# A change to a kernel

A Trainium2 kernel in raw Bass. Each change is traced through the code before it is run; then its result is given, and at the end why.

## The inputs

From the reference program:

~~~python
kernel_name = 'mk_recurrent_d1_jaxref_r8_f075e5'
~~~

The reference program's inputs, by name, type and shape:

~~~text
L0_attn_x: float32 [2, 1024, 128]
L0_attn_W_in: float32 [384, 128]
L0_attn_conv_w: float32 [192, 4]
L0_attn_conv_b: float32 [192]
L0_attn_W_gates: float32 [384, 192]
L0_attn_b_gates: float32 [384]
L0_attn_forget_base: float32 [192]
L0_attn_W_out: float32 [128, 192]
L0_ffn_Wqkv: float32 [6, 128, 3072]
L0_ffn_q_scale: float32 [6, 64]
L0_ffn_k_scale: float32 [6, 64]
L0_ffn_Wo: float32 [6, 1024, 128]
L0_ffn_ln_g: float32 [6, 128]
L0_ffn_ln_b: float32 [6, 128]
L0_ffn_W1: float32 [6, 128, 682]
L0_ffn_b1: float32 [6, 682]
L0_ffn_W2: float32 [6, 341, 128]
L0_ffn_b2: float32 [6, 128]
~~~

## The kernel

This version passes the check below. Parts that the changes do not touch are left out, as marked.

~~~python
# ... lines 1 to 5 stand in the diff
F32 = mybir.dt.float32
I32 = mybir.dt.int32
ALU = mybir.AluOpType
ACT = mybir.ActivationFunctionType
AX = mybir.AxisListType
P = 128
B, SEQ, DIM = 2, 1024, 128
TILES = SEQ // P
HIDDEN, CONV_K = 192, 4
HID_LO, HID_HI = P, HIDDEN - P
DEPTH, HEADS, DH, WINDOW = 6, 16, 64, 32
INNER = HEADS * DH
HP = HEADS // 2
FF = int(DIM * 4 * 2 / 3)
FF_CHUNKS = [(c, min(P, FF - c)) for c in range(0, FF, P)]
QK_SCALE = 8.0
MASKED = -1e30
LN_EPS = 1e-5
NORM_FLOOR_SQ = 1e-24
STEPS = DEPTH * TILES
LOOP = 6
DRAIN = 5
# ... lines 28 to 33 stand in the diff
    order = []
    for b in range(B):
        if valid(i):
            order += [("qkv", b, 0), ("qkv", b, 1)]
        if b == 0 and valid(i - 3):
            order += ["centre"]
        if valid(i):
            order += [("qkv", b, 2), ("qkv", b, 3)]
# ... lines 42 to 73 left out
def build(nc, a):
    with ExitStack() as ctx:
        def sb(name, shape, dt=F32):
            return ctx.enter_context(nc.sbuf_tensor(name, shape, dt))
        def sem(name):
            return ctx.enter_context(nc.semaphore(name))
        x = sb("x", [P, B, 1 + SEQ])
        xmid = sb("xmid", [P, B, 1 + SEQ])
        branch = sb("branch", [P, B, SEQ])
# ... lines 83 to 98 stand in the diff
        lnv = sb("lnv", [P, NT])
        rstd = sb("rstd", [P, NT])
        nw = sb("nw", [P, NT])
        ve = sb("ve", [P, NT])
        w_in = sb("w_in", [P, 2 * HIDDEN])
        wg_lo = sb("wg_lo", [P, 2 * HIDDEN])
        wg_hi = sb("wg_hi", [P, 2 * HIDDEN])
        wo_lo = sb("wo_lo", [P, DIM])
        wo_hi = sb("wo_hi", [P, DIM])
        par = sb("par", [P, 2, 8])
# ... lines 109 to 119 stand in the diff
        s_st, s_ve, s_ln, s_y0, s_nw, s_xn = sem("r_stats"), sem("r_var"), sem("r_lnv"), sem("r_rstd0"), sem("r_newton"), sem("r_xn")
        s_tr, s_xT = sem("r_transposed"), sem("r_xT")
        s_sp, s_spe = sem("r_softplus"), sem("r_softplus_exp")
        s_pe = sem("r_phase_done")
        s_xh, s_conv, s_f, s_i, s_al, s_a2, s_be, s_g = (sem("r_xh"), sem("r_conv"), sem("r_forget"), sem("r_input"),
# ... lines 125 to 138 stand in the diff
                sp.dma_start(wg_lo[:, :], a["w_gates_t"][0:HID_LO, :]).then_inc(s_w, 16)
                sp.dma_start(wg_hi[0:HID_HI, :], a["w_gates_t"][HID_LO:HIDDEN, :]).then_inc(s_w, 16)
                sp.dma_start(wg_hi[HID_HI:P, :], a["w_gates_t"][HID_LO:HIDDEN, :]).then_inc(s_w, 16)
                sp.dma_start(wo_lo[:, :], a["w_out_t"][0:HID_LO, :]).then_inc(s_w, 16)
# ... lines 143 to 160 stand in the diff
                    v.bn_aggr(mv[:, t, :], stats[:, t, :]).then_inc(s_st, 1)
                dve.wait_ge(s_st, 2 * NT)
                v.tensor_scalar(ve[:, :], mv[:, :, 1], LN_EPS, None, ALU.add).then_inc(s_ve, 1)
                dve.wait_ge(s_y0, 1)
                v.tensor_tensor(nw[:, :], rstd[:, :], rstd[:, :], ALU.mult).then_inc(s_nw, 1)
                dve.wait_ge(s_nw, 1)
                v.tensor_tensor(nw[:, :], nw[:, :], ve[:, :], ALU.mult).then_inc(s_nw, 1)
                dve.wait_ge(s_nw, 2)
                v.tensor_scalar(nw[:, :], nw[:, :], -0.5, 1.5, ALU.mult, ALU.add).then_inc(s_nw, 1)
                dve.wait_ge(s_nw, 3)
                v.tensor_tensor(rstd[:, :], rstd[:, :], nw[:, :], ALU.mult).then_inc(s_nw, 1)
                dve.wait_ge(s_nw, 4)
                for t in range(NT):
                    v.tensor_scalar(xt[:, t, :], xt[:, t, :], mv[:, t, 0:1], rstd[:, t:t + 1],
                                    ALU.subtract, ALU.mult).then_inc(s_xn, 1)
                dve.wait_ge(s_w, 8 * 16)
# ... lines 177 to 189 left out
                link(v.tensor_tensor(tmp[3][:, :, :], tmp[3][:, :, :], e[:, :, :], ALU.mult))
                link(v.tensor_tensor(tmp[4][:, :, :], tmp[3][:, :, :], tmp[3][:, :, :], ALU.mult))
                link(v.tensor_scalar(tmp[5][:, :, :], tmp[4][:, :, :], 1.0 / 17, 1.0 / 15, ALU.mult, ALU.add))
                for k in (13, 11, 9, 7, 5, 3, 1):
                    link(v.tensor_tensor(tmp[5][:, :, :], tmp[5][:, :, :], tmp[4][:, :, :], ALU.mult))
                    link(v.tensor_scalar(tmp[5][:, :, :], tmp[5][:, :, :], 1.0 / k, None, ALU.add))
                link(v.tensor_tensor(tmp[5][:, :, :], tmp[5][:, :, :], tmp[3][:, :, :], ALU.mult))
                link(v.tensor_scalar(tmp[6][:, :, :], fb, 0.0, None, ALU.max))
# ... lines 198 to 209 stand in the diff
                        if k == 0:
# ... lines 211 to 242 stand in the diff
                s = nc.scalar
                act.wait_ge(s_ve, 1)
                act.wait_ge(s_set, 4)
# ... lines 246 to 322 stand in the diff
        def sem(name):
# ... lines 324 to 343 stand in the diff
        sq = per_stream("sq", [P, 2 * INNER])
        ss, rinv, newt = (per_stream(n, [P, 2 * HEADS + B]) for n in ("ss", "rinv", "newt"))
# ... lines 346 to 358 stand in the diff
        ps_qn = [ctx.enter_context(nc.psum_tensor(f"ps_qn{i}", [P, COLS], F32)) for i in range(2)]
        ps_tr = [ctx.enter_context(nc.psum_tensor(f"ps_tr{i}", [P, COLS], F32)) for i in range(2)]
        ps_s = ctx.enter_context(nc.psum_tensor("ps_s", [P, HP, 2, 2 * WINDOW], F32))
# ... lines 362 to 370 stand in the diff
        def streams(name):
            return [sem(f"{name}{b}") for b in range(B)]
        tab_ready = sem("tab_ready")
        xs_ready, ss_sum, ss_ready, newton = map(streams, ("xs_ready", "ss_sum", "ss_ready", "newton"))
        rotated, added, qk_ready = map(streams, ("rotated", "added", "qk_ready"))
        v_carried, v_moved = map(streams, ("v_carried", "v_moved"))
        k_carried = streams("k_carried")
        s_full, s_read = sem("scores_filled"), sem("scores_read")
        max_ready, shifted, exp_ready, sum_ready, rec_ready, probs_ready = map(streams, (
            "max_ready", "shifted", "exp_ready", "sum_ready", "rec_ready", "probs_ready"))
        fx_ready, diag_ready, fxn_ready, gel_ready = map(sem, (
# ... lines 382 to 385 left out
        def cols(step, lead):
# ... lines 387 to 389 left out
        def wait_prev(eng, semaphore, value, step):
            if not (isinstance(step, int) and step == 0):
                eng.wait_ge(semaphore, value)
# ... lines 393 to 399 left out
        def steps(eng, half):
            for i in range(LOOP):
                half(i, 0)
                half(i, 1)
            with eng.Fori(LOOP, STEPS) as i:
                half(i, 0)
                half(i, 1)
            for i in range(STEPS, STEPS + DRAIN):
                half(i, 0)
                half(i, 1)
# ... lines 410 to 443 stand in the diff
                        return
                    if isinstance(j, int) and j == 0:
                        sp.wait_ge(cleared, 1)
                    else:
                        wait_fill(sp, pv_full, pv_order, i, ("pv", b, 1))
                    sp.dma_start(v_back[b][0:WINDOW, :], v_own[b][P - WINDOW:P, :]).then_inc(v_carried[b], 16)
                    wait_fill(sp, qn_done, qn_order, j, ("qkv", b, 5))
                    sp.dma_start(v_back[b][WINDOW:P, :], v_new[b][0:P - WINDOW, :]).then_inc(v_moved[b], 16)
                    sp.wait_ge(v_carried[b], (j + 1) * 16)
                    sp.dma_start(v_own[b][:, :], v_new[b][:, :]).then_inc(v_moved[b], 16)
# ... lines 454 to 465 stand in the diff
                    for b in range(B):
                        move_v(i, b)
                    for b in range(B):
# ... lines 469 to 493 stand in the diff
                            for b in range(B):
                                move_v(t, b)
                    elif l < DEPTH:
                        with sp.Fori(5, TILES - 1) as t:
                            for b in range(B):
                                move_v(i + t, b)
                    move_v(i + TILES - 1, 0)
# ... lines 501 to 505 left out
            def _(pe):
                mm, tr = nc.tensor.matmul, nc.tensor.transpose
# ... lines 508 to 513 left out
                def qkv(i, b, chunks):
# ... lines 515 to 518 left out
                    pe.wait_ge(wqkv_in[chunks[0] // 2], (layer_of(i) + 1) * 16)
# ... lines 520 to 583 left out
                def out_projection(i, b):
# ... lines 585 to 589 left out
                    if valid(j):
                        pe.wait_ge(wo_in, (layer_of(j) + 1) * 16)
# ... lines 592 to 596 left out
                    if b == 0 and valid(m):
                        pe.wait_ge(w2_in, (layer_of(m) + 1) * 32)
# ... lines 599 to 608 left out
                def ffn_broadcast(i):
# ... lines 610 to 614 left out
                    mm(ps_pv[bank][:, DOWN], ones[:, :], flat(diag), start=True, stop=True).then_inc(pv_full[bank], 1)
                def ffn_centre(i):
# ... lines 617 to 621 left out
                    mm(ps_qn[bank][:, 0:B * P], centre_w[:, :], flat(fx), start=True, stop=True).then_inc(qn_full[bank], 1)
                def ffn_up(i, c):
# ... lines 624 to 626 left out
                    if c == 0:
                        pe.wait_ge(w1_in, (layer_of(m) + 1) * 32)
# ... lines 629 to 634 left out
                def half(i, b):
# ... lines 636 to 657 left out
                pe.wait_ge(cleared, 1)
                pe.wait_ge(centre_ready, 1)
                steps(pe, half)
            @block.scalar
            def _(act):
# ... lines 663 to 679 left out
                def evac_qkv(i, b, chunks):
                    if not valid(i):
                        return
                    for c in chunks:
                        bank, n = fill(qn_order, i, ("qkv", b, c))
                        act.wait_ge(qn_full[bank], n)
                        if c < 4:
# ... lines 687 to 691 left out
                            f(sq[b][:, c * COLS:(c + 1) * COLS], ps_qn[bank][:, :], ACT.Square).then_inc(qn_done[bank], 1)
                        else:
                            if c == 4:
                                wait_prev(act, v_moved[b], i * 32, i)
                            f(v_new[b][:, (c - 4) * COLS:(c - 3) * COLS], ps_qn[bank][:, :], ACT.Copy).then_inc(qn_done[bank], 1)
# ... lines 697 to 746 left out
                def ffn_gelu(i, c):
# ... lines 748 to 755 left out
                    f(hid[0:w, c, :, :].rearrange("p b t -> p (b t)"), ps_qn[bank][0:w, B * P:2 * B * P], ACT.Gelu,
                      bias=b1[0:w, len(FF_CHUNKS) + c:len(FF_CHUNKS) + c + 1], scale=1.0).then_inc(gel_ready, 1)
                def half(i, b):
# ... lines 759 to 778 left out
            def _(dve):
# ... lines 780 to 787 left out
                def square_sums(s, b):
# ... lines 789 to 793 left out
                    v.tensor_reduce(ss[b][:, 0:2 * HEADS], sq[b][:, :].rearrange("p (h d) -> p h d", d=DH),
                                    AX.X, ALU.add).then_inc(ss_sum[b], 1)
# ... lines 796 to 801 left out
                def sine(s, b, k):
# ... lines 803 to 809 left out
                    for c in (2 * k, 2 * k + 1):
                        wait_fill(dve, qn_done, qn_order, s, ("qkv", b, c))
                    part = slice(k * INNER, (k + 1) * INNER)
                    swapped = qk[b][:, part].rearrange("p (h s d) -> p h s d", s=2, d=DH // 2)[:, :, ::-1, :]
                    v.tensor_tensor(t2[:, part].rearrange("p (h s d) -> p h s d", s=2, d=DH // 2), swapped,
                                    tab[:, 2 * k + 1:2 * k + 2, :].rearrange("p o (s d) -> p o s d", s=2)
                                    .broadcast_to([P, HEADS, 2, DH // 2]), ALU.mult).then_inc(rotated[b], 1)
                def cosine(s, b, k):
# ... lines 818 to 821 left out
                    v.tensor_tensor(src, src, tab[:, 2 * k:2 * k + 1, :].broadcast_to([P, HEADS, DH]),
                                    ALU.mult).then_inc(rotated[b], 1)
                def inverse_root(s, b, n, k):
                    lo = 0 if valid(s) else 2 * HEADS
                    hi = 2 * HEADS + B if b == 0 and valid(n) else 2 * HEADS
# ... lines 827 to 848 left out
                def carry_k(i, b):
# ... lines 850 to 853 left out
                    v.tensor_tensor(kT[b][:, :, 0:WINDOW], kT[b][:, :, P:P + WINDOW],
                                    first[:, at(j), :].broadcast_to([P, HP, WINDOW]), ALU.mult).then_inc(k_carried[b], 1)
                def masked(j, b):
# ... lines 857 to 861 left out
                    v.tensor_tensor(flat, ps_s[:, :, :, :].rearrange("p m u k -> p m (u k)"),
                                    mask[:, at(j), :].broadcast_to([P, HP, P]), ALU.add).then_inc(s_read, 1)
# ... lines 864 to 869 left out
                def row_sums(j, b):
# ... lines 871 to 873 left out
                    v.tensor_reduce(rsum[b][:, :], pr[b][:, :, :, :].rearrange("p m u k -> p (m u) k"), AX.X,
                                    ALU.add).then_inc(sum_ready[b], 1)
                def row_recips(j, b):
                    if not valid(j):
                        return
                    dve.wait_ge(sum_ready[b], j + 1)
# ... lines 880 to 885 left out
                def take_out0(i):
# ... lines 887 to 897 left out
                    if valid(m):
                        dve.wait_ge(b2_in, (layer_of(m) + 1) * 16)
# ... lines 900 to 903 left out
                def take_out1(i):
# ... lines 905 to 916 left out
                    if valid(m):
                        dve.wait_ge(pv_done[bank], k)
                        dve.wait_ge(gb_in, (layer_of(m) + 1) * 16)
                        v.tensor_scalar(fxn[:, :, :], fxn[:, :, :], ln_gb[:, SM_G:SM_G + 1], ln_gb[:, SM_B:SM_B + 1],
                                        ALU.mult, ALU.add).then_inc(fxn_ready, 1)
                def ffn_shift(i):
# ... lines 923 to 930 left out
                    v.tensor_copy(fx[64:P, :, :], xmid[64:P, :, cols(n, 0)]).then_inc(fx_ready, 1)
# ... lines 932 to 942 left out
                def ffn_gate(i, c):
# ... lines 944 to 950 left out
                    v.scalar_tensor_tensor(gel, ps_qn[bank][0:w, 0:B * P], b1[0:w, c:c + 1], gel,
                                           ALU.add, ALU.mult).then_inc(qn_done[bank], 1)
# ... lines 953 to 998 left out
                    root(4)
                    ffn_gate(i, 1)
                    root(*range(5, NEWTON))
                    ffn_diag(i)
                    ffn_gate(i, 2)
                def half(i, b):
                    if b:
# ... lines 1006 to 1022 stand in the diff
                wait_fill(dve, pv_done, pv_order, STEPS + DRAIN - 1, ("out", 0))
            @block.gpsimd
            def _(pool):
                g = nc.gpsimd
                def tables(i):
                    if not valid(i):
                        return
                    wait_prev(pool, rotated[1], 4 * i, i)
                    g.tensor_tensor(tab[:, :, :].rearrange("p k d -> p (k d)").unsqueeze(1),
                                    rot[:, at(i), :], scales[:, bass.ds(layer_of(i), 1), :],
                                    ALU.mult).then_inc(tab_ready, 1)
                def add(s, b, k):
# ... lines 1035 to 1039 left out
                    part = slice(k * INNER, (k + 1) * INNER)
                    g.tensor_tensor(qkr[b][:, part], qk[b][:, part], t2[:, part], ALU.add).then_inc(added[b], 1)
                def scale(s, b, k):
# ... lines 1043 to 1047 left out
                    part = qkr[b][:, k * INNER:(k + 1) * INNER].rearrange("p (h d) -> p h d", d=DH)
                    g.tensor_tensor(part, part, rinv[b][:, k * HEADS:(k + 1) * HEADS].unsqueeze(2)
                                    .broadcast_to([P, HEADS, DH]), ALU.mult).then_inc(qk_ready[b], 1)
# ... lines 1051 to 1057 left out
                def scale_probs(j, b):
# ... lines 1059 to 1062 left out
                    g.tensor_tensor(rows, rows, rrec[b][:, :].unsqueeze(2).broadcast_to([P, 2 * HP, 2 * WINDOW]),
                                    ALU.mult).then_inc(probs_ready[b], 1)
                def half(i, b):
# ... lines 1066 to 1074 left out
                pool.wait_ge(consts, 64)
                steps(pool, half)
def combine(nc, a, x, branch, ident):
    with ExitStack() as ctx:
        def sem(name):
            return ctx.enter_context(nc.semaphore(name))
        NT = B * TILES
        sig = ctx.enter_context(nc.sbuf_tensor("sig", [P, B, SEQ], F32))
        xin = ctx.enter_context(nc.sbuf_tensor("xin", [P, NT, DIM], F32))
        out = ctx.enter_context(nc.sbuf_tensor("outs", [P, NT, DIM], F32))
# ... lines 1085 to 1121 stand in the diff
def rotary_constants():
    f = np.float32
    half = np.arange(0, DH, 2, dtype=f)
    inv_freq = (f(1.0) / np.power(f(10000.0), half / f(DH))).astype(f)
    t = np.arange(SEQ, dtype=f)
    freqs = (t[:, None] * inv_freq[None, :]).astype(f)
    base = ((half + f(0.4 * DH)) / f(1.4 * DH)).astype(f)
    power = ((t - f(SEQ // 2)) / f(WINDOW // 2)).astype(f)
    scale = np.power(base[None, :], power[:, None]).astype(f)
# ... lines 1131 to 1142 left out
    for par in range(2):
# ... lines 1144 to 1148 left out
def kernel(L0_attn_x, L0_attn_W_in, L0_attn_conv_w, L0_attn_conv_b, L0_attn_W_gates, L0_attn_b_gates,
# ... lines 1150 to 1160 left out
    scales = np.concatenate([qs, qs[:, swap], ks, ks[:, swap]], 1).reshape(-1)
    small = np.zeros((DEPTH, P, SMALL), np.float32)
    small[:, :, SM_G], small[:, :, SM_B], small[:, :, SM_B2] = np.asarray(L0_ffn_ln_g), np.asarray(L0_ffn_ln_b), np.asarray(L0_ffn_b2)
    b1 = np.asarray(L0_ffn_b1)
# ... lines 1165 to 1167 left out
    first = np.ones((P, TILES, WINDOW), np.float32)
# ... lines 1169 to 1181 left out
~~~

## The check

Each version is built for the chip and then run in the instruction-level simulator with its race detector on. The run must end, and the outputs must be finite and agree with the reference within bounds. A version can fail by a data race, a semaphore race, a deadlock, NaN or inf, wrong values, a read of memory that it has not written, or a refusal by the build. The simulator fills memory that was never written with NaN and refuses most reads of bytes that still belong to an earlier tile.

## Change 1, to the kernel above

~~~diff
--- before.py
+++ after.py
@@ -1,5 +1,6 @@
 import math
 from contextlib import ExitStack
+from types import SimpleNamespace
 import numpy as np
 import concourse.bass as bass
 from concourse import mybir
@@ -28,6 +29,8 @@
 COLS = 512
 SM_G, SM_B, SM_B2, SM_VAL, SM_GATE = 0, 1, 2, 3, 6
 SMALL = 9
+def valid(step):
+    return not isinstance(step, int) or 0 <= step < STEPS
 def valid(step):
     return not isinstance(step, int) or 0 <= step < STEPS
 def qn_order(i):
@@ -83,16 +86,19 @@
         ident = sb("ident", [P, P])
         eps_col = sb("eps_col", [P, 1])
         s_const = sem("const_loaded")
-        recurrent_branch(nc, a, x, branch, ident, eps_col, s_const)
-        layers(nc, a, x, xmid, ident)
+        w = layer_tiles(nc, ctx, a, xmid)
+        recurrent_branch(nc, a, x, branch, ident, eps_col, s_const, w)
+        layers(nc, a, x, xmid, ident, w)
         combine(nc, a, x, branch, ident)
-def recurrent_branch(nc, a, x, branch, ident, eps_col, s_const):
+def recurrent_branch(nc, a, x, branch, ident, eps_col, s_const, w):
     with ExitStack() as ctx:
         def sb(name, shape, dt=F32):
             return ctx.enter_context(nc.sbuf_tensor(name, shape, dt))
         def sem(name):
             return ctx.enter_context(nc.semaphore(name))
         NT = B * TILES
+        X_PARTS = 4
+        PART = NT // X_PARTS
         xt = sb("xt", [P, NT, DIM])
         stats = sb("stats", [P, NT, 6])
         mv = sb("mv", [P, NT, 2])
@@ -109,11 +115,12 @@
         c8 = sb("c8", [P, 2, 1])
         one_col = sb("one_col", [P, 1])
         tmp = [sb(f"sp{i}", [P, 2, 1]) for i in range(8)]
+        GROUPS = (0, 2, 1)
         xh = sb("xh", [P, 3, CONV_K - 1 + SEQ])
         y = sb("y", [P, 3, SEQ])
         alpha = sb("alpha", [P, 3, SEQ])
         sig_in = sb("sig_in", [P, 3, SEQ])
-        beta = sb("beta", [P, 3, SEQ])
+        drive = sb("drive", [P, 3, SEQ])
         gate = sb("gate", [P, 3, SEQ])
         ps = ctx.enter_context(nc.psum_tensor("ps_rec", [P, 8, COLS], F32))
         s_x, s_w, s_set = sem("r_x"), sem("r_w"), sem("r_set")
@@ -125,14 +132,19 @@
                                                          sem("r_alpha"), sem("r_alpha_sq"), sem("r_beta"), sem("r_gate"))
         s_dr, s_h = sem("r_drive"), sem("r_h")
         s_out = sem("r_branch")
+        XH, GATE, FORGET, INPUT, OUT = range(5)
         def bank(g, half):
             return 2 * g + half
-        def proj(pe, lhs_of, first):
-            pass
+        def both(g):
+            return ps[:, 2 * g:2 * g + 2, :].rearrange("p a b -> p (a b)")
+        def phase_group(phase, g):
+            return 2 * phase + (1 if g == 0 else 2)
         with nc.Block() as block:
             @block.sync
             def _(sp):
-                sp.dma_start(xt[:, :, :], a["x"].rearrange("b (t p) d -> p (b t) d", p=P)).then_inc(s_x, 16)
+                xin = a["x"].rearrange("b (t p) d -> p (b t) d", p=P)
+                for q in range(X_PARTS):
+                    sp.dma_start(xt[:, q * PART:(q + 1) * PART, :], xin[:, q * PART:(q + 1) * PART, :]).then_inc(s_x, 16)
                 sp.dma_start(ident[:, :], a["ident"]).then_inc(s_const, 16)
                 sp.dma_start(w_in[:, :], a["w_in_t"]).then_inc(s_w, 16)
                 sp.dma_start(par[:, :, :], a["rec_par"]).then_inc(s_w, 16)
@@ -143,18 +155,25 @@
                 sp.dma_start(wo_hi[0:HID_HI, :], a["w_out_t"][HID_LO:HIDDEN, :]).then_inc(s_w, 16)
                 sp.dma_start(wo_hi[HID_HI:P, :], a["w_out_t"][HID_LO:HIDDEN, :]).then_inc(s_w, 16)
                 sp.wait_ge(s_w, 8 * 16)
-                sp.wait_ge(s_const, 16)
+                sp.dma_start(w.rot[:, :, :], a["rot"]).then_inc(w.consts, 16)
+                sp.dma_start(w.scales[:, :, :].rearrange("p l d -> p (l d)"), a["scales"].partition_broadcast(P)).then_inc(w.consts, 16)
+                sp.dma_start(w.mask[:, :, :], a["mask"]).then_inc(w.consts, 16)
+                sp.dma_start(w.first[:, :, :], a["first"]).then_inc(w.consts, 16)
+                w.load_first(sp)
             @block.gpsimd
             def _(pool):
                 nc.gpsimd.memset(eps_col[:, :], LN_EPS).then_inc(s_set, 1)
                 nc.gpsimd.memset(one_col[:, :], 1e-6).then_inc(s_set, 1)
                 nc.gpsimd.memset(xh[:, :, 0:CONV_K - 1], 0.0).then_inc(s_set, 1)
                 nc.gpsimd.memset(x[:, :, 0:1], 0.0).then_inc(s_set, 1)
+                w.clear(nc.gpsimd)
+                pool.wait_ge(s_const, 16)
+                nc.gpsimd.tensor_scalar(w.centre_w[:, :], ident[:, :], -1.0 / DIM, None, ALU.add).then_inc(w.centre_ready, 1)
             @block.vector
             def _(dve):
                 v = nc.vector
-                dve.wait_ge(s_x, 16)
                 for t in range(NT):
+                    dve.wait_ge(s_x, 16 * (t // PART + 1))
                     v.bn_stats(stats[:, t, :], xt[:, t, :]).then_inc(s_st, 1)
                 dve.wait_ge(s_st, NT)
                 for t in range(NT):
@@ -198,12 +217,8 @@
                 link(v.tensor_scalar(tmp[5][:, :, :], tmp[5][:, :, :], 2.0, None, ALU.mult))
                 link(v.tensor_tensor(tmp[6][:, :, :], tmp[6][:, :, :], tmp[5][:, :, :], ALU.add))
                 link(v.tensor_scalar(c8[:, :, :], tmp[6][:, :, :], -8.0, None, ALU.mult))
-                for t in range(0, NT, 4):
-                    dve.wait_ge(s_tr, t // 4 + 1)
-                    v.tensor_copy(x[:, t // TILES, 1 + (t % TILES) * P:1 + (t % TILES + 4) * P],
-                                  ps[:, t // 4, :]).then_inc(s_xT, 1)
-                for g in range(3):
-                    dve.wait_ge(s_xh, g + 1)
+                for q, g in enumerate(GROUPS):
+                    dve.wait_ge(s_xh, q + 1)
                     pg = g // 2
                     for k in range(CONV_K):
                         src = xh[:, g, k:k + SEQ]
@@ -211,32 +226,31 @@
                             v.tensor_scalar(y[:, g, :], src, par[:, pg, 0:1], par[:, pg, 4:5],
                                             ALU.mult, ALU.add).then_inc(s_conv, 1)
                         else:
-                            dve.wait_ge(s_conv, CONV_K * g + k)
+                            dve.wait_ge(s_conv, CONV_K * q + k)
                             v.scalar_tensor_tensor(y[:, g, :], src, par[:, pg, k:k + 1], y[:, g, :],
                                                    ALU.mult, ALU.add).then_inc(s_conv, 1)
-                for g in range(3):
-                    dve.wait_ge(s_al, g + 1)
-                    v.tensor_tensor(beta[:, g, :], alpha[:, g, :], alpha[:, g, :], ALU.mult).then_inc(s_a2, 1)
-                    dve.wait_ge(s_a2, 2 * g + 1)
-                    v.tensor_scalar(beta[:, g, :], beta[:, g, :], -1.0, 1.0, ALU.mult, ALU.add).then_inc(s_a2, 1)
-                for g in range(3):
-                    dve.wait_ge(s_i, g + 1)
-                    v.tensor_tensor(y[:, g, :], y[:, g, :], sig_in[:, g, :], ALU.mult).then_inc(s_dr, 1)
-                for g in range(3):
-                    dve.wait_ge(s_be, g + 1)
-                    dve.wait_ge(s_dr, 3 + g)
-                    v.tensor_tensor(y[:, g, :], y[:, g, :], beta[:, g, :], ALU.mult).then_inc(s_dr, 1)
-                for g in range(3):
-                    dve.wait_ge(s_dr, 4 + g)
-                    v.tensor_tensor_scan(sig_in[:, g, :], alpha[:, g, :], y[:, g, :], 0.0,
+                dve.wait_ge(s_conv, 3 * CONV_K)
+                for q, g in enumerate(GROUPS):
+                    dve.wait_ge(s_al, q + 1)
+                    v.tensor_tensor(drive[:, g, :], alpha[:, g, :], alpha[:, g, :], ALU.mult).then_inc(s_a2, 1)
+                    dve.wait_ge(s_a2, 2 * q + 1)
+                    v.tensor_scalar(drive[:, g, :], drive[:, g, :], -1.0, 1.0, ALU.mult, ALU.add).then_inc(s_a2, 1)
+                for q, g in enumerate(GROUPS):
+                    dve.wait_ge(s_be, q + 1)
+                    v.tensor_tensor(drive[:, g, :], drive[:, g, :], y[:, g, :], ALU.mult).then_inc(s_dr, 1)
+                for q, g in enumerate(GROUPS):
+                    dve.wait_ge(s_i, q + 1)
+                    dve.wait_ge(s_dr, 3 if q == 0 else 3 + q)
+                    v.tensor_tensor(drive[:, g, :], drive[:, g, :], sig_in[:, g, :], ALU.mult).then_inc(s_dr, 1)
+                    dve.wait_ge(s_dr, 4 + q)
+                    v.tensor_tensor_scan(sig_in[:, g, :], alpha[:, g, :], drive[:, g, :], 0.0,
                                          ALU.mult, ALU.add).then_inc(s_h, 1)
-                for g in range(3):
-                    dve.wait_ge(s_h, 3 + g)
-                    dve.wait_ge(s_g, g + 1)
+                    dve.wait_ge(s_h, 2 * q + 1)
+                    dve.wait_ge(s_g, q + 1)
                     v.tensor_tensor(gate[:, g, :], gate[:, g, :], sig_in[:, g, :], ALU.mult).then_inc(s_h, 1)
-                for q in range(4):
-                    dve.wait_ge(s_pe, 5)
-                    v.tensor_copy(branch[:, q // 2, (q % 2) * COLS:(q % 2 + 1) * COLS], ps[:, q, :]).then_inc(s_out, 1)
+                for half in range(2):
+                    dve.wait_ge(s_pe, 2 * OUT + 1)
+                    v.tensor_copy(branch[:, 0, half * COLS:(half + 1) * COLS], ps[:, half, :]).then_inc(s_out, 1)
                 dve.wait_ge(s_out, 4)
             @block.scalar
             def _(act):
@@ -246,77 +260,153 @@
                 s.activation(lnv[:, :], ve[:, :], ACT.Ln).then_inc(s_ln, 1)
                 act.wait_ge(s_ln, 1)
                 s.activation(rstd[:, :], lnv[:, :], ACT.Exp, scale=-0.5).then_inc(s_y0, 1)
+                for t in range(0, NT, 4):
+                    act.wait_ge(s_tr, t // 4 + 1)
+                    s.activation(x[:, t // TILES, 1 + (t % TILES) * P:1 + (t % TILES + 4) * P], ps[:, t // 4, :],
+                                 ACT.Copy).then_inc(s_xT, 1)
                 act.wait_ge(s_sp, 2)
                 s.activation(tmp[1][:, :, :], tmp[0][:, :, :], ACT.Exp, scale=-1.0).then_inc(s_spe, 1)
-                act.wait_ge(s_pe, 1)
-                for g in range(3):
-                    s.activation(xh[:, g, CONV_K - 1:CONV_K - 1 + SEQ],
-                                 ps[:, 2 * g:2 * g + 2, :].rearrange("p a b -> p (a b)"), ACT.Copy).then_inc(s_xh, 1)
-                act.wait_ge(s_pe, 2)
-                for g in range(3):
-                    s.activation(alpha[:, g, :], ps[:, 2 * g:2 * g + 2, :].rearrange("p a b -> p (a b)"), ACT.Sigmoid,
-                                 bias=par[:, g // 2, 5:6], scale=1.0).then_inc(s_f, 1)
-                act.wait_ge(s_pe, 3)
-                for g in range(3):
-                    s.activation(sig_in[:, g, :], ps[:, 2 * g:2 * g + 2, :].rearrange("p a b -> p (a b)"), ACT.Sigmoid,
-                                 bias=par[:, g // 2, 6:7], scale=1.0).then_inc(s_i, 1)
+                for g in GROUPS:
+                    act.wait_ge(s_pe, phase_group(XH, g))
+                    s.activation(xh[:, g, CONV_K - 1:CONV_K - 1 + SEQ], both(g), ACT.Copy).then_inc(s_xh, 1)
+                for g in GROUPS:
+                    act.wait_ge(s_pe, phase_group(GATE, g))
+                    s.activation(gate[:, g, :], both(g), ACT.Gelu).then_inc(s_g, 1)
+                for g in GROUPS:
+                    act.wait_ge(s_pe, phase_group(FORGET, g))
+                    s.activation(alpha[:, g, :], both(g), ACT.Sigmoid, bias=par[:, g // 2, 5:6], scale=1.0).then_inc(s_f, 1)
                 act.wait_ge(s_sp, 26)
-                for g in range(3):
-                    act.wait_ge(s_f, g + 1)
+                for q, g in enumerate(GROUPS):
+                    act.wait_ge(s_f, q + 1)
                     s.activation(alpha[:, g, :], alpha[:, g, :], ACT.Exp, scale=c8[:, g // 2, :]).then_inc(s_al, 1)
-                for g in range(3):
-                    act.wait_ge(s_a2, 2 * g + 2)
-                    s.activation(beta[:, g, :], beta[:, g, :], ACT.Sqrt, bias=one_col[:, :], scale=1.0).then_inc(s_be, 1)
-                act.wait_ge(s_pe, 4)
-                for g in range(3):
-                    s.activation(gate[:, g, :], ps[:, 2 * g:2 * g + 2, :].rearrange("p a b -> p (a b)"),
-                                 ACT.Gelu).then_inc(s_g, 1)
+                for q, g in enumerate(GROUPS):
+                    act.wait_ge(s_a2, 2 * q + 2)
+                    s.activation(drive[:, g, :], drive[:, g, :], ACT.Sqrt, bias=one_col[:, :], scale=1.0).then_inc(s_be, 1)
+                for g in GROUPS:
+                    act.wait_ge(s_pe, phase_group(INPUT, g))
+                    s.activation(sig_in[:, g, :], both(g), ACT.Sigmoid, bias=par[:, g // 2, 6:7], scale=1.0).then_inc(s_i, 1)
+                for half in range(2):
+                    act.wait_ge(s_pe, 2 * OUT + 2)
+                    s.activation(branch[:, 1, half * COLS:(half + 1) * COLS], ps[:, 2 + half, :], ACT.Copy).then_inc(s_out, 1)
             @block.tensor
             def _(pe):
+                mm = nc.tensor.matmul
                 pe.wait_ge(s_const, 16)
                 for t in range(NT):
                     pe.wait_ge(s_xn, t + 1)
                     m = nc.tensor.transpose(ps[:, t // 4, (t % 4) * P:(t % 4 + 1) * P], xt[:, t, :], ident[:, :])
                     if t % 4 == 3:
                         m.then_inc(s_tr, 1)
-                pe.wait_ge(s_xT, 4)
                 pe.wait_ge(s_w, 8 * 16)
-                def from_x(c0):
+                def from_x(c0, b):
                     for half in range(2):
-                        for b in range(B):
-                            rhs = x[:, b, 1 + half * COLS:1 + (half + 1) * COLS]
-                            nc.tensor.matmul(ps[:, bank(b, half), :], w_in[:, c0:c0 + HID_LO], rhs, start=True, stop=True)
-                            m = nc.tensor.matmul(ps[HID_HI * b:HID_HI * (b + 1), bank(2, half), :],
-                                                 w_in[:, c0 + HID_LO:c0 + HIDDEN], rhs, start=True, stop=True)
+                        pe.wait_ge(s_xT, 2 * b + half + 1)
+                        rhs = x[:, b, 1 + half * COLS:1 + (half + 1) * COLS]
+                        mm(ps[:, bank(b, half), :], w_in[:, c0:c0 + HID_LO], rhs, start=True, stop=True)
+                        m = mm(ps[HID_HI * b:HID_HI * (b + 1), bank(2, half), :], w_in[:, c0 + HID_LO:c0 + HIDDEN], rhs,
+                               start=True, stop=True)
                     m.then_inc(s_pe, 1)
-                def from_y(c0):
-                    for half in range(2):
-                        cols = slice(half * COLS, (half + 1) * COLS)
-                        for b in range(B):
-                            hi = slice(HID_HI * b, HID_HI * (b + 1))
-                            for out, m0, m1 in ((ps[:, bank(b, half), :], c0, c0 + HID_LO),
-                                                (ps[hi, bank(2, half), :], c0 + HID_LO, c0 + HIDDEN)):
-                                nc.tensor.matmul(out, wg_lo[:, m0:m1], y[:, b, cols], start=True, stop=False)
-                                m = nc.tensor.matmul(out, wg_hi[hi, m0:m1], y[hi, 2, cols], start=False, stop=True)
-                    m.then_inc(s_pe, 1)
-                from_x(HIDDEN)
-                pe.wait_ge(s_conv, 3 * CONV_K)
-                pe.wait_ge(s_xh, 3)
-                from_y(0)
-                pe.wait_ge(s_f, 3)
-                from_y(HIDDEN)
-                pe.wait_ge(s_i, 3)
-                from_x(0)
-                pe.wait_ge(s_g, 3)
-                pe.wait_ge(s_h, 6)
-                for b in range(B):
+                def from_y(c0, b):
                     hi = slice(HID_HI * b, HID_HI * (b + 1))
                     for half in range(2):
                         cols = slice(half * COLS, (half + 1) * COLS)
-                        nc.tensor.matmul(ps[:, 2 * b + half, :], wo_lo[:, :], gate[:, b, cols], start=True, stop=False)
-                        m = nc.tensor.matmul(ps[:, 2 * b + half, :], wo_hi[hi, :], gate[hi, 2, cols], start=False, stop=True)
-                m.then_inc(s_pe, 1)
-def layers(nc, a, x, xmid, ident):
+                        for out, m0, m1 in ((ps[:, bank(b, half), :], c0, c0 + HID_LO),
+                                            (ps[hi, bank(2, half), :], c0 + HID_LO, c0 + HIDDEN)):
+                            mm(out, wg_lo[:, m0:m1], y[:, b, cols], start=True, stop=False)
+                            m = mm(out, wg_hi[hi, m0:m1], y[hi, 2, cols], start=False, stop=True)
+                    m.then_inc(s_pe, 1)
+                for b in range(B):
+                    from_x(HIDDEN, b)
+                for b in range(B):
+                    pe.wait_ge(s_xh, 2 + b)
+                    from_x(0, b)
+                for b in range(B):
+                    pe.wait_ge(s_g, 2 + b)
+                    pe.wait_ge(s_conv, (2 + b) * CONV_K)
+                    from_y(0, b)
+                for b in range(B):
+                    pe.wait_ge(s_f, 2 + b)
+                    from_y(HIDDEN, b)
+                for b in range(B):
+                    pe.wait_ge(s_i, 3)
+                    pe.wait_ge(s_h, 4 + 2 * b)
+                    hi = slice(HID_HI * b, HID_HI * (b + 1))
+                    for half in range(2):
+                        cols = slice(half * COLS, (half + 1) * COLS)
+                        mm(ps[:, 2 * b + half, :], wo_lo[:, :], gate[:, b, cols], start=True, stop=False)
+                        m = mm(ps[:, 2 * b + half, :], wo_hi[hi, :], gate[hi, 2, cols], start=False, stop=True)
+                    m.then_inc(s_pe, 1)
+def layer_tiles(nc, ctx, a, xmid):
+    def sb(name, shape, dt=F32):
+        return ctx.enter_context(nc.sbuf_tensor(name, shape, dt))
+    def sem(name):
+        return ctx.enter_context(nc.semaphore(name))
+    def per_stream(name, shape):
+        return [sb(f"{name}{b}", shape) for b in range(B)]
+    w = SimpleNamespace()
+    w.wqkv = sb("wqkv", [P, 3 * INNER])
+    w.wo = sb("wo", [P, HP, DIM])
+    w.w1 = sb("w1", [P, 2 * FF])
+    w.w2 = sb("w2", [P, len(FF_CHUNKS), DIM])
+    w.ln_gb = sb("ln_gb", [P, SM_B2])
+    w.b2 = sb("b2", [P, 2])
+    w.b1 = sb("b1", [P, SMALL - SM_VAL])
+    w.rot = sb("rot", [P, TILES, 4 * DH])
+    w.scales = sb("scales", [P, DEPTH, 4 * DH])
+    w.mask = sb("mask", [P, TILES, P])
+    w.first = sb("first", [P, TILES, WINDOW])
+    w.centre_w = sb("centre_w", [P, P])
+    w.mean_col = sb("mean_col", [P, 1])
+    w.ones = sb("ones", [P, P])
+    w.v_own = per_stream("v_own", [P, INNER])
+    w.v_back = per_stream("v_back", [P, INNER])
+    w.qbd = sb("qbd", [P, HP, 4, 2, WINDOW])
+    w.kT = per_stream("kT", [P, HP, WINDOW + P])
+    w.pbd = sb("pbd", [P, HP, 2, 2, 2, WINDOW])
+    w.consts, w.cleared, w.centre_ready = sem("consts_loaded"), sem("cleared"), sem("centre_w_ready")
+    w.wqkv_in = [sem(f"w{n}_loaded") for n in "qkv"]
+    w.wo_in, w.gb_in, w.w1_in, w.w2_in, w.b2_in = map(sem, (
+        "wo_loaded", "ln_gb_loaded", "w1_loaded", "w2_loaded", "b2_loaded"))
+    def load_wqkv(sp, l, part):
+        c = slice(part * INNER, (part + 1) * INNER)
+        sp.dma_start(w.wqkv[:, c], a["Wqkv"][l, :, c]).then_inc(w.wqkv_in[part], 16)
+    def load_wo(sp, l):
+        sp.dma_start(w.wo[:, :, :], a["Wo"][l, :, :].rearrange("(c p) n -> p c n", p=P)).then_inc(w.wo_in, 16)
+    def load_gb(sp, l):
+        sp.dma_start(w.ln_gb[:, :], a["small"][l, :, 0:SM_B2]).then_inc(w.gb_in, 16)
+    def load_w1(sp, l):
+        sp.dma_start(w.w1[:, :], a["W1"][l, :, :]).then_inc(w.w1_in, 16)
+    def load_b1(sp, l):
+        sp.dma_start(w.b1[:, :], a["small"][l, :, SM_VAL:SMALL]).then_inc(w.w1_in, 16)
+    def load_w2(sp, l):
+        sp.dma_start(w.w2[:, 0:2, :], a["W2"][l, 0:2 * P, :].rearrange("(c p) n -> p c n", p=P)).then_inc(w.w2_in, 16)
+        sp.dma_start(w.w2[0:FF - 2 * P, 2, :], a["W2"][l, 2 * P:FF, :]).then_inc(w.w2_in, 16)
+    def load_b2(sp, l):
+        sp.dma_start(w.b2[:, :], a["small"][l, :, SM_B2:SM_B2 + 2]).then_inc(w.b2_in, 16)
+    def load_first(sp):
+        for part in range(3):
+            load_wqkv(sp, 0, part)
+        load_wo(sp, 0)
+        load_gb(sp, 0)
+        load_w1(sp, 0)
+        load_b1(sp, 0)
+        load_w2(sp, 0)
+        load_b2(sp, 0)
+    def clear(g):
+        for b in range(B):
+            g.memset(w.kT[b][:, :, :], 0.0)
+            g.memset(w.v_own[b][:, :], 0.0)
+            g.memset(w.v_back[b][:, :], 0.0)
+        g.memset(w.qbd[:, :, :, :, :], 0.0)
+        g.memset(w.pbd[:, :, :, :, :, :], 0.0)
+        g.memset(xmid[:, :, 0:1], 0.0)
+        g.memset(w.ones[:, :], 1.0)
+        g.memset(w.mean_col[:, :], 1.0 / DIM).then_inc(w.cleared, 1)
+    w.load_wqkv, w.load_wo, w.load_gb, w.load_w1, w.load_b1, w.load_w2, w.load_b2 = (
+        load_wqkv, load_wo, load_gb, load_w1, load_b1, load_w2, load_b2)
+    w.load_first, w.clear = load_first, clear
+    return w
+def layers(nc, a, x, xmid, ident, w):
     with ExitStack() as ctx:
         def sb(name, shape, dt=F32):
             return ctx.enter_context(nc.sbuf_tensor(name, shape, dt))
@@ -324,20 +414,8 @@
             return ctx.enter_context(nc.semaphore(name))
         def per_stream(name, shape):
             return [sb(f"{name}{b}", shape) for b in range(B)]
-        wqkv = sb("wqkv", [P, 3 * INNER])
-        wo = sb("wo", [P, HP, DIM])
-        w1 = sb("w1", [P, 2 * FF])
-        w2 = sb("w2", [P, len(FF_CHUNKS), DIM])
-        ln_gb = sb("ln_gb", [P, SM_B2])
-        b2 = sb("b2", [P, 2])
-        b1 = sb("b1", [P, SMALL - SM_VAL])
-        rot = sb("rot", [P, TILES, 4 * DH])
-        scales = sb("scales", [P, DEPTH, 4 * DH])
-        mask = sb("mask", [P, TILES, P])
-        first = sb("first", [P, TILES, WINDOW])
-        centre_w = sb("centre_w", [P, P])
-        mean_col = sb("mean_col", [P, 1])
-        ones = sb("ones", [P, P])
+        wqkv, wo, w1, w2, ln_gb, b2, b1, rot, scales, mask, first, centre_w, mean_col, ones, v_own, v_back, qbd, kT, pbd = (
+            w.wqkv, w.wo, w.w1, w.w2, w.ln_gb, w.b2, w.b1, w.rot, w.scales, w.mask, w.first, w.centre_w, w.mean_col, w.ones, w.v_own, w.v_back, w.qbd, w.kT, w.pbd)
         tab = sb("tab", [P, 4, DH])
         xs = per_stream("xs", [P, P])
         qk = per_stream("qk", [P, 2 * INNER])
@@ -346,13 +424,8 @@
         t2 = sb("t2", [P, 2 * INNER])
         qkr = per_stream("qkr", [P, 2 * INNER])
         v_new = per_stream("v_new", [P, INNER])
-        v_own = per_stream("v_own", [P, INNER])
-        v_back = per_stream("v_back", [P, INNER])
-        qbd = sb("qbd", [P, HP, 4, 2, WINDOW])
-        kT = per_stream("kT", [P, HP, WINDOW + P])
         pr = per_stream("pr", [P, HP, 2, 2 * WINDOW])
         rmax, rsum, rrec = (per_stream(n, [P, 2 * HP]) for n in ("rmax", "rsum", "rrec"))
-        pbd = sb("pbd", [P, HP, 2, 2, 2, WINDOW])
         oT = sb("oT", [P, HP, 2, 2 * WINDOW])
         fx, fc, fsq, fxn, diag = (sb(n, [P, B, P]) for n in ("fx", "fc", "fsq", "fxn", "diag"))
         hid = sb("hid", [P, len(FF_CHUNKS), B, P])
@@ -362,9 +435,8 @@
         ps_pv = [ctx.enter_context(nc.psum_tensor(f"ps_pv{i}", [P, COLS], F32)) for i in range(2)]
         DOWN = slice(P, P + B * P)
         VAR = P + B * P
-        consts, cleared, centre_ready = sem("consts_loaded"), sem("cleared"), sem("centre_w_ready")
-        wqkv_in = [sem(f"w{n}_loaded") for n in "qkv"]
-        wo_in, gb_in, w1_in, w2_in, b2_in = map(sem, ("wo_loaded", "ln_gb_loaded", "w1_loaded", "w2_loaded", "b2_loaded"))
+        consts, cleared, centre_ready, wqkv_in, wo_in, gb_in, w1_in, w2_in, b2_in = (
+            w.consts, w.cleared, w.centre_ready, w.wqkv_in, w.wo_in, w.gb_in, w.w1_in, w.w2_in, w.b2_in)
         qn_full, qn_done = [[sem(f"qn_{n}{i}") for i in range(2)] for n in ("filled", "evacuated")]
         tr_full, tr_done = [[sem(f"tr_{n}{i}") for i in range(2)] for n in ("filled", "evacuated")]
         pv_full, pv_done = [[sem(f"pv_{n}{i}") for i in range(2)] for n in ("filled", "evacuated")]
@@ -410,34 +482,6 @@
         with nc.Block() as block:
             @block.sync
             def _(sp):
-                def load_wqkv(l, part):
-                    c = slice(part * INNER, (part + 1) * INNER)
-                    sp.dma_start(wqkv[:, c], a["Wqkv"][l, :, c]).then_inc(wqkv_in[part], 16)
-                def load_wo(l):
-                    sp.dma_start(wo[:, :, :], a["Wo"][l, :, :].rearrange("(c p) n -> p c n", p=P)).then_inc(wo_in, 16)
-                def load_gb(l):
-                    sp.dma_start(ln_gb[:, :], a["small"][l, :, 0:SM_B2]).then_inc(gb_in, 16)
-                def load_w1(l):
-                    sp.dma_start(w1[:, :], a["W1"][l, :, :]).then_inc(w1_in, 16)
-                def load_b1(l):
-                    sp.dma_start(b1[:, :], a["small"][l, :, SM_VAL:SMALL]).then_inc(w1_in, 16)
-                def load_w2(l):
-                    sp.dma_start(w2[:, 0:2, :], a["W2"][l, 0:2 * P, :].rearrange("(c p) n -> p c n", p=P)).then_inc(w2_in, 16)
-                    sp.dma_start(w2[0:FF - 2 * P, 2, :], a["W2"][l, 2 * P:FF, :]).then_inc(w2_in, 16)
-                def load_b2(l):
-                    sp.dma_start(b2[:, :], a["small"][l, :, SM_B2:SM_B2 + 2]).then_inc(b2_in, 16)
-                for part in range(3):
-                    load_wqkv(0, part)
-                sp.dma_start(rot[:, :, :], a["rot"]).then_inc(consts, 16)
-                sp.dma_start(scales[:, :, :].rearrange("p l d -> p (l d)"), a["scales"].partition_broadcast(P)).then_inc(consts, 16)
-                sp.dma_start(mask[:, :, :], a["mask"]).then_inc(consts, 16)
-                sp.dma_start(first[:, :, :], a["first"]).then_inc(consts, 16)
-                load_wo(0)
-                load_gb(0)
-                load_w1(0)
-                load_b1(0)
-                load_w2(0)
-                load_b2(0)
                 def move_v(i, b):
                     j = i - 1
                     if not valid(j):
@@ -454,12 +498,12 @@
                 def load_next_wqkv(l):
                     i = l * TILES + TILES - 1
                     wait_fill(sp, qn_full, qn_order, i, ("qkv", 1, 1))
-                    load_wqkv(l + 1, 0)
+                    w.load_wqkv(sp, l + 1, 0)
                     move_v(i, 1)
                     wait_fill(sp, qn_full, qn_order, i, ("qkv", 1, 3))
-                    load_wqkv(l + 1, 1)
+                    w.load_wqkv(sp, l + 1, 1)
                     wait_fill(sp, qn_full, qn_order, i, ("qkv", 1, 5))
-                    load_wqkv(l + 1, 2)
+                    w.load_wqkv(sp, l + 1, 2)
                 for l in range(DEPTH + 1):
                     i = l * TILES
                     again = 0 < l < DEPTH
@@ -469,25 +513,25 @@
                         move_v(i + 1, b)
                     if again:
                         wait_fill(sp, pv_full, pv_order, i + 1, ("out", 1))
-                        load_wo(l)
+                        w.load_wo(sp, l)
                     for b in range(B):
                         move_v(i + 2, b)
                     if again:
                         sp.wait_ge(fxn_ready, i)
-                        load_gb(l)
+                        w.load_gb(sp, l)
                     for b in range(B):
                         move_v(i + 3, b)
                     if again:
                         wait_fill(sp, qn_full, qn_order, i + 3, ("up", 2))
-                        load_w1(l)
+                        w.load_w1(sp, l)
                         wait_fill(sp, qn_done, qn_order, i + 3, ("up", 2))
-                        load_b1(l)
+                        w.load_b1(sp, l)
                     move_v(i + 4, 0)
                     if again:
                         wait_fill(sp, pv_full, pv_order, i + 4, ("out", 0))
-                        load_w2(l)
+                        w.load_w2(sp, l)
                         wait_fill(sp, pv_done, pv_order, i + 4, ("out", 0))
-                        load_b2(l)
+                        w.load_b2(sp, l)
                     move_v(i + 4, 1)
                     if l == 0:
                         for t in range(5, TILES - 1):
@@ -1006,17 +1050,6 @@
                         half1(i)
                     else:
                         half0(i)
-                for b in range(B):
-                    v.memset(kT[b][:, :, :], 0.0)
-                    v.memset(v_own[b][:, :], 0.0)
-                    v.memset(v_back[b][:, :], 0.0)
-                v.memset(qbd[:, :, :, :, :], 0.0)
-                v.memset(pbd[:, :, :, :, :, :], 0.0)
-                v.memset(xmid[:, :, 0:1], 0.0)
-                v.memset(ones[:, :], 1.0)
-                v.memset(mean_col[:, :], 1.0 / DIM).then_inc(cleared, 1)
-                v.tensor_scalar(centre_w[:, :], ident[:, :], -1.0 / DIM, None, ALU.add).then_inc(centre_ready, 1)
-                dve.wait_ge(cleared, 1)
                 dve.wait_ge(consts, 64)
                 shift_in(0, 0)
                 steps(dve, half)
@@ -1085,37 +1118,46 @@
         ps = ctx.enter_context(nc.psum_tensor("ps_out", [P, 4, COLS], F32))
         xin_in, sig_ready, silu_ready, prod_ready, tr_full, sum_ready, out_sent = map(sem, (
             "c_input", "c_sigmoid", "c_silu", "c_product", "c_transposed", "c_sum", "c_out"))
+        QUARTERS = 4
+        def quarter(t, q, lead=0):
+            return t[:, q // 2, lead + (q % 2) * COLS:lead + (q % 2 + 1) * COLS]
         with nc.Block() as block:
             @block.sync
             def _(sp):
-                sp.dma_start(xin[:, :, :], a["x"].rearrange("b (t p) d -> p (b t) d", p=P)).then_inc(xin_in, 16)
-                for q in range(4):
+                tokens = a["x"].rearrange("b (t p) d -> p (b t) d", p=P)
+                for q in range(QUARTERS):
+                    sp.dma_start(xin[:, 4 * q:4 * q + 4, :], tokens[:, 4 * q:4 * q + 4, :]).then_inc(xin_in, 16)
+                for q in range(QUARTERS):
                     sp.wait_ge(sum_ready, q + 1)
                     sp.dma_start(a["out"].rearrange("b (t p) d -> p (b t) d", p=P)[:, 4 * q:4 * q + 4, :],
                                  out[:, 4 * q:4 * q + 4, :]).then_inc(out_sent, 16)
-                sp.wait_ge(out_sent, 64)
+                sp.wait_ge(out_sent, 16 * QUARTERS)
             @block.scalar
             def _(act):
-                for b in range(B):
-                    nc.scalar.activation(sig[:, b, :], x[:, b, 1:1 + SEQ], ACT.Sigmoid).then_inc(sig_ready, 1)
+                for q in range(QUARTERS):
+                    nc.scalar.activation(quarter(sig, q), quarter(x, q, 1), ACT.Sigmoid).then_inc(sig_ready, 1)
             @block.vector
             def _(dve):
-                for b in range(B):
-                    dve.wait_ge(sig_ready, b + 1)
-                    nc.vector.tensor_tensor(sig[:, b, :], sig[:, b, :], x[:, b, 1:1 + SEQ], ALU.mult).then_inc(silu_ready, 1)
-                    dve.wait_ge(silu_ready, b + 1)
-                    nc.vector.tensor_tensor(sig[:, b, :], sig[:, b, :], branch[:, b, :], ALU.mult).then_inc(prod_ready, 1)
-                dve.wait_ge(xin_in, 16)
-                for q in range(4):
+                v = nc.vector
+                def add_input(q):
+                    dve.wait_ge(xin_in, 16 * QUARTERS)
                     dve.wait_ge(tr_full, q + 1)
-                    nc.vector.tensor_tensor(out[:, 4 * q:4 * q + 4, :].rearrange("p t d -> p (t d)"), ps[:, q, :],
-                                            xin[:, 4 * q:4 * q + 4, :].rearrange("p t d -> p (t d)"), ALU.add).then_inc(sum_ready, 1)
+                    v.tensor_tensor(out[:, 4 * q:4 * q + 4, :].rearrange("p t d -> p (t d)"), ps[:, q, :],
+                                    xin[:, 4 * q:4 * q + 4, :].rearrange("p t d -> p (t d)"), ALU.add).then_inc(sum_ready, 1)
+                for q in range(QUARTERS):
+                    dve.wait_ge(sig_ready, q + 1)
+                    v.tensor_tensor(quarter(sig, q), quarter(sig, q), quarter(x, q, 1), ALU.mult).then_inc(silu_ready, 1)
+                    dve.wait_ge(silu_ready, q + 1)
+                    v.tensor_tensor(quarter(sig, q), quarter(sig, q), quarter(branch, q), ALU.mult).then_inc(prod_ready, 1)
+                    if q > 0:
+                        add_input(q - 1)
+                add_input(QUARTERS - 1)
             @block.tensor
             def _(pe):
                 for t in range(NT):
                     b, k = t // TILES, t % TILES
-                    if k == 0:
-                        pe.wait_ge(prod_ready, b + 1)
+                    if t % 4 == 0:
+                        pe.wait_ge(prod_ready, t // 4 + 1)
                     m = nc.tensor.transpose(ps[:, t // 4, (t % 4) * P:(t % 4 + 1) * P], sig[:, b, k * P:(k + 1) * P], ident[:, :])
                     if t % 4 == 3:
                         m.then_inc(tr_full, 1)
~~~

### Trace

1. Hunks in the diff's order.
- Import of `SimpleNamespace`; a second, identical `valid`.
- `build`: `layer_tiles` makes `w` before the recurrent branch and passes it on.
- Recurrent setup: `X_PARTS`=4, `PART`=4, `GROUPS`=(0, 2, 1), `beta` renamed `drive`, phase helpers.
- Sync: `xt` arrives in four DMAs on `s_x`; the layer constants and first weights load here.
- Pool: `w.clear` and `centre_w` move here from the layers' Vector stream.
- Vector: per-part waits on `s_x`; reordered groups; `x` copies removed; half of the `branch` copies kept.
- Scalar: `x` evacuation, reordered phases, `branch[:, 1]`.
- Tensor: each phase split by b, with gate projection second.
- Layers: tiles and semaphores taken from `w`; loads go through `w.load_*`.
- Combine: work by quarters, four input DMAs on `xin_in`.

2. Space during the recurrent block, bytes per partition. The outer tiles are 8200+8200+8192+512+4 = 25108. `layer_tiles` sums to 84180 (`wqkv` 12288, `kT` 10240, six tiles of 8192 counting `rot`, `qbd`, `pbd`, and `v_own` and `v_back` as pairs, and the rest). The recurrent tiles are about 88.4 thousand: `xh` 12324, five of 12288, `xt` 8192, weights about 5.6 thousand. The total is near 198 thousand, against about 208 KiB = 212992 usable, so it fits with some 14 KiB to spare.

3. PSUM handover from the transposes to the first projection. Transposes fill banks 0 to 3, four to a bank. Scalar waits `s_tr` ≥ t//4+1 and copies the bank into `x`. `from_x(HIDDEN, 0)` waits `s_xT` ≥ 1 and writes banks 0 and 4, then ≥ 2 for banks 1 and 5. With b=1 it waits 3 and 4 for banks 2 and 3. Each bank is evacuated before it is overwritten, and each wait also covers the `x` columns read.

4. Do the phase counts agree with `phase_group`? Tensor increments `s_pe` once per (phase, b): XH 1, 2; GATE 3, 4; FORGET 5, 6; INPUT 7, 8; output 9, 10. Group 0 waits 2·phase+1, groups 1 and 2 wait 2·phase+2. Group 2 occupies banks 4 and 5, which both b write, so the later count is right for it.
- `from_x(0, 0)` waits `s_xh` ≥ 2, meaning groups 0 and 2 are out; it writes banks 0, 1, 4, 5. With b=1 it waits 3, adding group 1.
- `from_y(0, b)` waits `s_g` 2+b and `s_conv` 8 or 12. Eight covers groups 0 and 2, the rows of `y` that b=0 reads.
- `from_y(HIDDEN, b)` waits `s_f` 2+b in the same way.
- Output waits `s_i` ≥ 3 and `s_h` 4 or 6. At 4 the gates of groups 0 and 2 are complete.

No bank is rewritten under a reader.

5. Vector arithmetic waits. `s_dr` takes three increments from drive·y. For q=0 the wait is 3, the product raises it to 4, and the scan waits 4; q=1 waits 4, raises to 5, waits 5; q=2 waits 5, then 6. `s_h`: scan 1, gate 2; scan 3, gate 4; scan 5, gate 6, matching `2 * q + 1`. `s_a2` is 2q+1 for Vector and 2q+2 for the square root. The scan overwrites `sig_in[:, g]` only after the product that reads it, through `4 + q`. The counts balance.

6. Is there a cycle? Scalar now waits `s_tr` before `s_sp` ≥ 2. Tensor's transposes need only `s_xn` and `s_const`, and Vector issues `s_xn` before the softplus chain. Later Scalar needs `s_sp` ≥ 26, which Vector reaches before its convolution loop. The GATE evacuation needs `s_pe` 3 and 4, which need only `s_xh`. Everything moves forward.

7. `s_out` receives two increments from Vector and two from Scalar, and the only wait shown is 4, the sum of all. No partial value is tested, so which arrives first is immaterial.

8. Four DMAs on one semaphore. Sync issues, without any wait between them, `xt[:, q * PART:(q + 1) * PART, :]` with `.then_inc(s_x, 16)` for q = 0 to 3. Vector then runs `dve.wait_ge(s_x, 16 * (t // PART + 1))`: t=0 waits 16, t=4 waits 32, t=8 waits 48, t=12 waits 64. Can 16 be reached without the first DMA being complete? The Trainium skill's DMA page says a transfer runs on up to 16 engines that finish independently, each posting +1, and that two DMAs in flight sharing a semaphore can satisfy a wait before the earlier one has landed. Each part here has 128 partitions, so it uses 16 engines. Fifteen increments of part 0 and one of part 1 make 16. `bn_stats(stats[:, 0, :], xt[:, 0, :])` may then read rows still in flight.

9. Could issue order on the one Sync queue rescue that wait? The same page says completion is not FIFO per issuing engine and that nothing orders DMAs across the 16 engines. Sync has no `wait_ge(s_x, ...)` between the issues. Only the last wait, 64, demands every increment; 16, 32 and 48 can each be met by different sets. The version before had one DMA and one wait of 16, so this is new.

10. Other shared DMA semaphores for comparison. `s_w` is waited at the full 8·16. `w.consts` is waited at 64 after four loads. `w1_in` is waited at 32 per layer after its pair. In combine, `add_input` waits `16 * QUARTERS`, the full total, for every q. `s_x` alone is tested at partial sums.

11. Moved clears. `w.clear` memsets on Pool and increments `cleared` on the last; `centre_w` reads `ident` after `pool.wait_ge(s_const, 16)`. All operands are SBUF, legal for Pool. Tensor and Sync in the layers still wait `cleared` and `centre_ready`. `load_first` fills persistent tiles that the recurrent block does not touch, and its increments are the ones the layers wait for.

12. Combine. Vector reads `ps[:, q - 1, :]` after `tr_full` ≥ q while Tensor writes bank q: different banks. Tensor waits `prod_ready` ≥ t//4+1 at t = 0, 4, 8, 12, the quarter it then reads. That agrees.

13. Weighing: phases, banks, space and clears hold up. The fault is the partial waits on `s_x` with four unordered DMAs in flight. The ambiguous increments exist on every run, because no line orders parts 1 to 3 after the wait of 16. The unordered read of `xt` follows from it, so the semaphore is the first thing at fault. The forecast is a semaphore race at `dve.wait_ge(s_x, 16 * (t // PART + 1))`.

Verdict before the run: it fails with a semaphore race (chance of passing: 6 in 100).

### Result

The version failed with a semaphore race.

~~~text
SemaphoreRace: DVE (I-102) waits for semaphore $112 r_x >= 16, which can be met by SP (I-52) (incremented it to 16) and also by SP (I-55) (incremented it to 64): on hardware the wait may pass after either.
~~~

## Trying a fix

Steps 8 and 9 found this fault. DVE (I-102) is the first part's wait, `r_x` at least 16. SP (I-52) can bring the count to 16, and SP (I-55), recorded at 64, can contribute early too. Each part needs its own semaphore, which keeps the split load unserialised.

~~~diff
--- before.py
+++ after.py
@@ -124,5 +124,5 @@
         gate = sb("gate", [P, 3, SEQ])
         ps = ctx.enter_context(nc.psum_tensor("ps_rec", [P, 8, COLS], F32))
-        s_x, s_w, s_set = sem("r_x"), sem("r_w"), sem("r_set")
+        s_x, s_w, s_set = [sem(f"r_x{q}") for q in range(X_PARTS)], sem("r_w"), sem("r_set")
         s_st, s_ve, s_ln, s_y0, s_nw, s_xn = sem("r_stats"), sem("r_var"), sem("r_lnv"), sem("r_rstd0"), sem("r_newton"), sem("r_xn")
         s_tr, s_xT = sem("r_transposed"), sem("r_xT")
@@ -145,5 +145,5 @@
                 xin = a["x"].rearrange("b (t p) d -> p (b t) d", p=P)
                 for q in range(X_PARTS):
-                    sp.dma_start(xt[:, q * PART:(q + 1) * PART, :], xin[:, q * PART:(q + 1) * PART, :]).then_inc(s_x, 16)
+                    sp.dma_start(xt[:, q * PART:(q + 1) * PART, :], xin[:, q * PART:(q + 1) * PART, :]).then_inc(s_x[q], 16)
                 sp.dma_start(ident[:, :], a["ident"]).then_inc(s_const, 16)
                 sp.dma_start(w_in[:, :], a["w_in_t"]).then_inc(s_w, 16)
@@ -174,5 +174,5 @@
                 v = nc.vector
                 for t in range(NT):
-                    dve.wait_ge(s_x, 16 * (t // PART + 1))
+                    dve.wait_ge(s_x[t // PART], 16)
                     v.bn_stats(stats[:, t, :], xt[:, t, :]).then_inc(s_st, 1)
                 dve.wait_ge(s_st, NT)
~~~

Each semaphore now has one DMA and one full count of 16, so no other part can satisfy its wait; tiles 0 to 3 read part 0, and so on. Three more semaphores are needed, which should fit. The other shared load counts are tested at their totals. The remaining risk is a fault hidden behind this one, perhaps in the moved clears across blocks or a left-out use of `s_x`; a pass is likely. Chance of passing: 80 in 100.

The patched version passed the check.

The run confirms that with one semaphore per part the check passes, and it shows no second fault behind the first; the patched version was not run on a chip. The patch cures the fault: each wait for 16 now counts one load only. The four-way load and its overlap stay, and three more semaphores are the price. The moved clears and the other hunks were not tested alone.

## Why change 1 failed

The Trainium skill's DMA page decides it: engines finish independently and out of issue order, so only the full total of a semaphore shared by DMAs in flight shows that all have landed. Before the change a single load fed the single wait, so its count was unambiguous. On a chip the values could be wrong: `bn_stats` could read rows still in flight, and the page reports such stale reads on trn2. No chip run of this kernel is shown.

The trace in hindsight. Steps 8 and 9 decided it.

Step 2 is false in "six tiles of 8192 counting `rot`, `qbd`, `pbd`, and `v_own` and `v_back` as pairs": that list makes five. The sum 84180 still recounts, as does the total near 198 thousand bytes.

Step 11 is false in "Tensor and Sync in the layers still wait `cleared` and `centre_ready`": of the two, Sync's printed lines wait for `cleared` alone, in `sp.wait_ge(cleared, 1)`.

The softplus count of 26 in step 6 leans partly on left-out lines. The patched version keeps the phase order, bank handover, clears and quarter split, so the simulator's check accepts those together; it settles nothing about the chip.

To carry over. When several DMAs share a semaphore, ask of each wait below the full total whether every increment that it does not count is ordered after the wait, or after the increments that it counts. Where neither holds, wait for the full total or give each DMA its own semaphore.
